# A change to a kernel

A Trainium2 kernel in Tile for eight cores. Each change is traced through the code before it is run; then its result is given, and at the end why.

## The kernel

This version passes the check below.

~~~python
import math
import concourse.bass as bass
from concourse import mybir
from concourse.masks import make_identity
AF = mybir.ActivationFunctionType
ALU = mybir.AluOpType
BF, F16, F32, I32, U32 = (
    mybir.dt.bfloat16,
    mybir.dt.float16,
    mybir.dt.float32,
    mybir.dt.int32,
    mybir.dt.uint32,
)
LAMBDA_INIT = 0.8 - 0.6 * math.exp(-0.3)
GROUPS = [list(range(8))]
L0_LIMIT = 68.0
L1_LIMIT = 78.0
F16_LIMIT = 3.0e7
def input_shard_spec():
    every = ("core_a", "core_b", "hbm")
    quad = ("core_b", "hbm")
    spec = {
        "L0_attn_X": ("core_a", None, None),
        "L0_attn_W_qkv": (None, quad),
        "L0_attn_W_out": (quad, None),
        "L1_attn_Wo": (None, every),
    }
    for n in ("Wq", "Wk", "Wv", "lambda_q1", "lambda_k1", "lambda_q2", "lambda_k2"):
        spec["L1_attn_" + n] = (every, None)
    return spec
def kernel(tc, ins, outs):
    nc = tc.nc
    V, S, G, T = nc.vector, nc.scalar, nc.gpsimd, nc.tensor
    out = outs[0]
    with (
        tc.tile_pool(name="cst", bufs=1) as cst,
        tc.tile_pool(name="ps", bufs=1, space=bass.MemoryType.PSUM) as ps,
    ):
        cur = {}
        def ptile(tag, shape, dt=F32):
            return ps.tile(shape, dt, name=tag, tag=tag, bufs=2)
        x = cst.tile([128, 8, 128], BF, name="x")
        xin = ins["L0_attn_X"][0].rearrange("(c p) f -> p c f", p=128)
        nc.sync.dma_start(out=x[:, 0:4, :], in_=xin[:, 0:4, :])
        nc.sync.dma_start(out=x[:, 4:8, :], in_=xin[:, 4:8, :])
        W = cst.tile([128, 768], BF, name="W")
        nc.scalar.dma_start(out=W[:], in_=ins["L0_attn_W_qkv"][:, :])
        Wo0 = cst.tile([128, 2, 128], BF, name="Wo0")
        nc.scalar.dma_start(out=Wo0[:], in_=ins["L0_attn_W_out"].rearrange("(j p) f -> p j f", p=128))
        pid_v = nc.vector.partition_id()
        b4 = nc.vector.snap((pid_v // 4) * 4)
        g2 = nc.vector.snap((pid_v % 4) * 2)
        rows = cst.tile([128, 128], BF, name="rows")
        G.memset(rows[:], 0.0)
        layout = [
            (0, 32, ins["L0_ffn_eb1"].rearrange("e (c p) -> (e c) p", p=128)),
            (32, 4, ins["L0_ffn_sb1"].rearrange("(c p) -> c p", p=128)),
            (36, 1, ins["L0_ffn_norm_weight"].rearrange("(c p) -> c p", p=128)),
            (37, 8, ins["L0_ffn_router_w"][:, :]),
            (45, 4, ins["L1_ffn_w1_s"].rearrange("(c p) -> c p", p=128)),
            (49, 4, ins["L1_ffn_w2_s"].rearrange("(c p) -> c p", p=128)),
            (53, 4, ins["L1_ffn_h1_s"].rearrange("(c p) -> c p", p=128)),
            (57, 4, ins["L1_ffn_h2_s"].rearrange("(c p) -> c p", p=128)),
            (61, 1, ins["L1_ffn_w3_s"].rearrange("(c p) -> c p", p=128)),
            (62, 2, ins["L1_attn_rms_scale"].rearrange("(c p) -> c p", p=128)),
            (64, 1, ins["L1_attn_lambda_q1"][:, :]),
            (65, 1, ins["L1_attn_lambda_k1"][:, :]),
            (66, 1, ins["L1_attn_lambda_q2"][:, :]),
            (67, 1, ins["L1_attn_lambda_k2"][:, :]),
        ]
        wq1 = cst.tile([128, 2, 128], BF, name="wq1")
        wk1 = cst.tile([128, 2, 128], BF, name="wk1")
        wv1 = cst.tile([128, 2, 128], BF, name="wv1")
        wo1 = cst.tile([128, 256], BF, name="wo1")
        nc.sync.dma_start(out=wq1[:], in_=ins["L1_attn_Wq"].rearrange("(j p) f -> p j f", p=128))
        nc.sync.dma_start(out=wk1[:], in_=ins["L1_attn_Wk"].rearrange("(j p) f -> p j f", p=128))
        nc.sync.dma_start(out=wv1[:], in_=ins["L1_attn_Wv"].rearrange("(j p) f -> p j f", p=128))
        nc.sync.dma_start(out=wo1[:], in_=ins["L1_attn_Wo"][:, :])
        for i, (r0, n, src) in enumerate(layout):
            nc.sync.dma_start(out=rows[r0 : r0 + n, :], in_=src)
        ew1 = cst.tile([128, 9, 512], BF, name="ew1")
        ew2 = cst.tile([128, 9, 4, 128], BF, name="ew2")
        nc.sync.dma_start(out=ew1[:, 0:8, :], in_=ins["L0_ffn_ew1"].rearrange("e d h -> d e h"))
        nc.sync.dma_start(out=ew1[:, 8, :], in_=ins["L0_ffn_sw1"][:, :])
        for e in range(8):
            nc.sync.dma_start(out=ew2[:, e], in_=ins["L0_ffn_ew2"][e].rearrange("(c p) o -> p c o", p=128))
        nc.sync.dma_start(out=ew2[:, 8], in_=ins["L0_ffn_sw2"].rearrange("(c p) o -> p c o", p=128))
        b2 = cst.tile([9, 128], BF, name="b2")
        nc.sync.dma_start(out=b2[0:8, :], in_=ins["L0_ffn_eb2"][:, :])
        nc.sync.dma_start(out=b2[8:9, :], in_=ins["L0_ffn_sb2"].rearrange("(c p) -> c p", p=128))
        w1n = cst.tile([128, 4, 128], BF, name="w1n")
        w2n = cst.tile([128, 4, 128], BF, name="w2n")
        h1n = cst.tile([128, 4, 512], BF, name="h1n")
        h2n = cst.tile([128, 4, 512], BF, name="h2n")
        w3n = cst.tile([128, 512], BF, name="w3n")
        nc.sync.dma_start(out=w1n[:], in_=ins["L1_ffn_w1_w"].rearrange("(c p) f -> p c f", p=128))
        nc.sync.dma_start(out=w2n[:], in_=ins["L1_ffn_w2_w"].rearrange("(c p) f -> p c f", p=128))
        nc.sync.dma_start(out=h1n[:], in_=ins["L1_ffn_h1_w"].rearrange("(c p) f -> p c f", p=128))
        nc.sync.dma_start(out=h2n[:], in_=ins["L1_ffn_h2_w"].rearrange("(c p) f -> p c f", p=128))
        nc.sync.dma_start(out=w3n[:], in_=ins["L1_ffn_w3_w"][:, :])
        id32 = cst.tile([128, 128], F32, name="id32")
        make_identity(nc, id32[:])
        idb = cst.tile([128, 128], BF, name="idb")
        idh = cst.tile([128, 128], F16, name="idh")
        V.tensor_copy(idb[:], id32[:])
        V.tensor_copy(idh[:], id32[:])
        ident = {F32: id32, BF: idb, F16: idh}
        ones32 = cst.tile([128, 128], F32, name="ones32")
        G.memset(ones32[:], 1.0)
        onesb = cst.tile([128, 1], BF, name="onesb")
        G.memset(onesb[:], 1.0)
        mhalf = cst.tile([128, 8], F32, name="mhalf")
        G.memset(mhalf[:], -0.5)
        bd = cst.tile([128, 128], F32, name="bd")
        G.memset(bd[:], 0.0)
        G.memset(bd[0:64, 0:64], 1.0)
        G.memset(bd[64:128, 64:128], 1.0)
        iota = cst.tile([128, 8], F32, name="iota")
        for e in range(8):
            G.memset(iota[:, e : e + 1], float(e))
        xo = cst.tile([128, 2, 128], BF, name="xo")
        V.tensor_copy(xo[:], x[:, bass.ds(g2, 2), :])
        def rsqrt_into(o, var, eps, n=1):
            t = cur["wk"].tile([128, 8], F32, name="rs_t")
            V.tensor_scalar(out=t[:, 0:n], in0=var, scalar1=1.0, scalar2=eps, op0=ALU.mult, op1=ALU.add)
            G.tensor_tensor(out=o, in0=t[:, 0:n], in1=mhalf[:, 0:n], op=ALU.pow)
        def stats(src, name):
            st = cur["wk"].tile([128, 6], F32, name="bst")
            V.bn_stats(st[:], src)
            mv = cur["wk"].tile([128, 2], F32, name=name)
            V.bn_aggr(mv[:], st[:])
            return mv
        pv = ptile("M", [128, 128], BF)
        T.transpose(pv[:], rows[:], idb[:])
        vec = cst.tile([128, 68], F32, name="vec")
        V.tensor_copy(vec[:], pv[:, 0:68])
        vecb = cst.tile([128, 36], BF, name="vecb")
        V.tensor_copy(vecb[:], pv[:, 0:36])
        nb1 = cst.tile([128, 36], F32, name="nb1")
        V.tensor_scalar(out=nb1[:], in0=vec[:, 0:36], scalar1=-1.0, scalar2=0.0, op0=ALU.mult, op1=ALU.add)
        gam = cst.tile([128, 2], F32, name="gam")
        gF = cst.tile([128, 1], F32, name="gF")
        def l0_guard():
            sq = cur["wk"].tile([128, 768], F32, name="sq", bufs=1)
            acc = cur["wk"].tile([128, 2], F32, name="sqacc")
            S.activation(sq[:], W[:], AF.Square, accum_out=acc[:, 0:1])
            S.activation(sq[:, 0:256], Wo0[:].rearrange("p a b -> p (a b)"), AF.Square, accum_out=acc[:, 1:2])
            pf = ptile("M", [128, 512])
            T.matmul(pf[:, 0:2], lhsT=ones32[:], rhs=acc[:], start=True, stop=True)
            f2 = cur["wk"].tile([128, 2], F32, name="f2")
            V.tensor_scalar(out=f2[:], in0=pf[:, 0:2], scalar1=1e17, scalar2=1.0, op0=ALU.min, op1=ALU.max)
            f1 = cur["wk"].tile([128, 1], F32, name="f1")
            V.tensor_tensor(out=f1[:], in0=f2[:, 0:1], in1=f2[:, 1:2], op=ALU.mult)
            V.tensor_scalar(out=gF[:], in0=f1[:], scalar1=F16_LIMIT, scalar2=0.0, op0=ALU.is_lt, op1=ALU.add)
            pg = ptile("O", [128, 4, 128])
            for p in range(2):
                for i in range(2):
                    w = W[:, p * 384 + i : (p + 1) * 384 : 3]
                    T.matmul(pg[:, 2 * p + i, :], lhsT=w, rhs=w, start=True, stop=True)
            gr = cur["wk"].tile([128, 4, 128], BF, name="gr", bufs=1)
            V.tensor_tensor(out=gr[:], in0=pg[:], in1=bd[:].unsqueeze(1).to_broadcast([128, 4, 128]), op=ALU.mult)
            pm = ptile("O", [128, 4, 128])
            for p in range(2):
                T.matmul(pm[:, p, :], lhsT=gr[:, 2 * p, :], rhs=gr[:, 2 * p + 1, :], start=True, stop=True)
                T.matmul(pm[:, 2 + p, :], lhsT=gr[:, 2 * p + 1, :], rhs=gr[:, 2 * p, :], start=True, stop=True)
            m = cur["wk"].tile([128, 4, 128], F32, name="gm", bufs=1)
            V.tensor_scalar(out=m[:], in0=pm[:], scalar1=1e16, scalar2=-1e16, op0=ALU.min, op1=ALU.max)
            pr = cur["wk"].tile([128, 2, 128], F32, name="gpr", bufs=1)
            V.tensor_tensor(out=pr[:], in0=m[:, 0:2, :], in1=m[:, 2:4, :], op=ALU.mult)
            rs = cur["wk"].tile([128, 2], F32, name="grs")
            V.tensor_reduce(out=rs[:], in_=pr[:], axis=mybir.AxisListType.X, op=ALU.add)
            pt = ptile("M", [128, 512])
            T.matmul(pt[:, 0:2], lhsT=bd[:], rhs=rs[:], start=True, stop=True)
            lim = (L0_LIMIT / (0.125 * 128.0)) ** 4
            V.tensor_scalar(out=gam[:], in0=pt[:, 0:2], scalar1=lim, scalar2=gF[:], op0=ALU.is_lt, op1=ALU.mult)
        def l0_head(DT):
            st = cur["st"].tile([128, 8, 6], F32, name="st0", tag="st0")
            mv = cur["st"].tile([128, 8, 2], F32, name="mv0", tag="mv0")
            rst = cur["st"].tile([128, 8], F32, name="rst0", tag="rst0")
            h = cur["st"].tile([128, 8, 128], DT, name="h0", tag="h0%s" % DT)
            hT = cur["st"].tile([128, 8, 128], DT, name="hT0", tag="hT0%s" % DT)
            for half in range(2):
                cs = range(4 * half, 4 * half + 4)
                sl = slice(4 * half, 4 * half + 4)
                for c in cs:
                    V.bn_stats(st[:, c, :], x[:, c, :])
                for c in cs:
                    V.bn_aggr(mv[:, c, :], st[:, c, :])
                rsqrt_into(rst[:, sl], mv[:, sl, 1], 1e-5, 4)
                pt = ptile("M", [128, 4, 128], DT)
                for c in cs:
                    V.tensor_scalar(out=h[:, c, :], in0=x[:, c, :], scalar1=mv[:, c, 0:1], scalar2=rst[:, c : c + 1], op0=ALU.subtract, op1=ALU.mult)
                    T.transpose(pt[:, c % 4, :], h[:, c, :], ident[DT][:])
                V.tensor_copy(hT[:, sl, :], pt[:])
            return hT
        def exchange(dst, src, pattern, kind):
            with tc.collective(replica_groups=GROUPS, shared_outs=[dst[:]], sems=1) as cc:
                (recv,) = cc.sems
                inc = cc.remote_dma_broadcast_einops(dst[:], src, remote_sem=recv, **{kind: pattern})
                cc.wait_inc(recv, inc, acquire=[dst[:]])
        def network(safe):
            D0 = F32 if safe else F16
            D1 = F32 if safe else BF
            sfx = "s" if safe else "f"
            hT = l0_head(D0)
            if safe:
                Wd = cur["st"].tile([128, 768], F32, name="W32")
                V.tensor_copy(Wd[:], W[:])
                Wod = cur["st"].tile([128, 2, 128], F32, name="Wo32")
                V.tensor_copy(Wod[:], Wo0[:])
            else:
                Wd, Wod = W, Wo0
            KT = [cur["st"].tile([128, 8, 128], D0, name="KT", tag="KT%d%s" % (p, sfx)) for p in range(2)]
            QT = [[cur["st"].tile([128, 4, 128], D0, name="QT", tag="QT%d%d%s" % (p, r, sfx)) for r in range(2)] for p in range(2)]
            Va = cur["st"].tile([128, 8, 4, 65], D0, name="Va", tag="Va" + sfx)
            G.memset(Va[:, :, :, 64:65], 1.0)
            hTr = hT[:].rearrange("d (g r) t -> d r g t", r=2)
            def scaled(o, i, g, eng):
                if safe:
                    V.tensor_copy(o, i)
                elif eng == "v":
                    V.tensor_scalar(out=o, in0=i, scalar1=g, scalar2=0.0, op0=ALU.mult, op1=ALU.add)
                else:
                    S.activation(o, i, AF.Copy, scale=g)
            def kproj(p):
                for half in range(2):
                    pk = ptile("M", [128, 4, 128])
                    T.matmul(pk[:], lhsT=Wd[:, p * 384 + 1 : (p + 1) * 384 : 3], rhs=hT[:, 4 * half : 4 * half + 4, :], start=True, stop=True)
                    scaled(KT[p][:, 4 * half : 4 * half + 4, :], pk[:], gF[:], "s" if half else "v")
            def qproj(p, r):
                pk = ptile("O", [128, 4, 128])
                T.matmul(pk[:], lhsT=Wd[:, p * 384 : (p + 1) * 384 : 3], rhs=hTr[:, r], start=True, stop=True)
                scaled(QT[p][r][:], pk[:], gam[:, p : p + 1], "s")
            def vproj(c2):
                pk = ptile("O", [128, 2, 256])
                for i in range(2):
                    T.matmul(pk[:, i, :], lhsT=hT[:, 2 * c2 + i, :], rhs=Wd[:, 2:768:3], start=True, stop=True)
                scaled(Va[:, 2 * c2 : 2 * c2 + 2, :, 0:64], pk[:].rearrange("p i (h d) -> p i h d", h=4), gF[:], "v" if c2 % 2 else "s")
            def attn0(p, r):
                On = cur["wk"].tile([128, 4, 128], D0, name="On", tag="On" + sfx)
                Os = [ptile("O", [128, 4, 65]) for j in range(2)]
                if not safe:
                    for c in range(8):
                        s = ptile("S", [128, 2, 512])
                        for j in range(2):
                            hs = slice(64 * j, 64 * j + 64)
                            T.matmul(s[:, j, :], lhsT=KT[p][hs, c, :], rhs=QT[p][r][hs], start=True, stop=True)
                        pt = cur["pp"].tile([128, 2, 512], BF, name="P0", tag="P", bufs=26)
                        S.activation(pt[:], s[:], AF.Exp, scale=0.125)
                        for j in range(2):
                            for g in range(4):
                                T.matmul(Os[j][:, g, :], lhsT=pt[:, j, g * 128 : (g + 1) * 128], rhs=Va[:, c, 2 * p + j, :],
                                         start=(c == 0 and g == 0), stop=(c == 7), skip_group_check=True)
                else:
                    for j in range(2):
                        hs = slice(64 * j, 64 * j + 64)
                        for g in range(4):
                            pT = safe_probs(lambda s, n: T.matmul(s[:, n, :], lhsT=QT[p][r][hs, g, :], rhs=KT[p][hs, 4 * n : 4 * n + 4, :], start=True, stop=True), 0.125)
                            for c in range(8):
                                T.matmul(Os[j][:, g, :], lhsT=pT[:, c, :], rhs=Va[:, c, 2 * p + j, :], start=(c == 0), stop=(c == 7))
                for j in range(2):
                    rl = cur["wk"].tile([128, 4], F32, name="rl0")
                    V.reciprocal(rl[:], Os[j][:, :, 64])
                    V.tensor_tensor(out=On[:, :, 64 * j : 64 * j + 64], in0=Os[j][:, :, 0:64], in1=rl[:].unsqueeze(2).to_broadcast([128, 4, 64]), op=ALU.mult)
                pt = ptile("M", [128, 4, 128], D0)
                for g in range(4):
                    T.transpose(pt[:, g, :], On[:, g, :], ident[D0][:])
                OT = cur["wk"].tile([128, 4, 128], D0, name="OT", tag="OT%d%s" % (p, sfx))
                V.tensor_copy(OT[:], pt[:])
                return OT
            def safe_probs(score, scale):
                s = ptile("S", [128, 2, 512])
                for n in range(2):
                    score(s, n)
                m = cur["wk"].tile([128, 1], F32, name="m")
                V.tensor_reduce(out=m[:], in_=s[:].rearrange("p a b -> p (a b)"), axis=mybir.AxisListType.X, op=ALU.max)
                nm = cur["wk"].tile([128, 1], F32, name="nm")
                V.tensor_scalar(out=nm[:], in0=m[:], scalar1=-scale, scalar2=0.0, op0=ALU.mult, op1=ALU.add)
                e = cur["wk"].tile([128, 8, 128], F32, name="e")
                S.activation(e[:].rearrange("p a b -> p (a b)"), s[:].rearrange("p a b -> p (a b)"), AF.Exp, scale=scale, bias=nm[:])
                pT = cur["wk"].tile([128, 8, 128], F32, name="pT")
                for n in range(2):
                    pt = ptile("M", [128, 4, 128])
                    for c in range(4):
                        T.transpose(pt[:, c, :], e[:, 4 * n + c, :], id32[:])
                    V.tensor_copy(pT[:, 4 * n : 4 * n + 4, :], pt[:])
                return pT
            def round0(r):
                OT = [attn0(p, r) for p in range(2)]
                po = ptile("M", [128, 4, 128])
                for g in range(4):
                    for p in range(2):
                        T.matmul(po[:, g, :], lhsT=OT[p][:, g, :], rhs=Wod[:, p, :], start=(p == 0), stop=(p == 1))
                snd = cur["wk"].tile([128, 8, 128], D0, name="snd", tag="snd" + sfx, bufs=1)
                G.memset(snd[:], 0.0)
                V.tensor_copy(snd[:, bass.ds(b4, 4), :], po[:])
                rcv = cur["wk"].tile([128, 8, 128], D0, name="rcv", tag="rcv" + sfx, bufs=1)
                exchange(rcv, snd[:], "R p S f -> S p R f", "rearrange")
                t2 = cur["wk"].tile([128, 4, 128], F32, name="t2", bufs=1)
                V.tensor_tensor(out=t2[:], in0=rcv[:, 0:4, :], in1=rcv[:, 4:8, :], op=ALU.add)
                V.tensor_tensor(out=t2[:, 0:2, :], in0=t2[:, 0:2, :], in1=t2[:, 2:4, :], op=ALU.add)
                o = cur["wk"].tile([128, 128], F32, name="o0")
                V.tensor_tensor(out=o[:], in0=t2[:, 0, :], in1=t2[:, 1, :], op=ALU.add)
                return o
            def residual(xin_, o, name):
                mv = stats(o, "mv_r")
                rs = cur["wk"].tile([128, 1], F32, name="rs_r")
                rsqrt_into(rs[:], mv[:, 1:2], 1e-5)
                t = cur["wk"].tile([128, 128], F32, name="ln_t")
                V.tensor_scalar(out=t[:], in0=o, scalar1=mv[:, 0:1], scalar2=rs[:], op0=ALU.subtract, op1=ALU.mult)
                xn = cur["wk"].tile([128, 128], F32, name=name)
                V.tensor_tensor(out=xn[:], in0=t[:], in1=xin_, op=ALU.add)
                return xn
            def ffn0(r, o):
                x1 = residual(xo[:, r, :], o[:], "x1")
                mv = stats(x1[:], "mv_n")
                rs = cur["wk"].tile([128, 1], F32, name="rs_n")
                t = cur["wk"].tile([128, 1], F32, name="rs_nt")
                V.tensor_scalar(out=t[:], in0=mv[:, 1:2], scalar1=1.0 + 1e-8, scalar2=1e-13, op0=ALU.mult, op1=ALU.add)
                G.tensor_tensor(out=rs[:], in0=t[:], in1=mhalf[:, 0:1], op=ALU.pow)
                n = cur["wk"].tile([128, 128], F32, name="n0")
                V.tensor_scalar(out=n[:], in0=x1[:], scalar1=mv[:, 0:1], scalar2=rs[:], op0=ALU.subtract, op1=ALU.mult)
                pn = ptile("M", [128, 512])
                T.transpose(pn[:, 0:128], n[:], id32[:])
                nTb = cur["wk"].tile([128, 128], BF, name="nTb")
                V.tensor_scalar(out=nTb[:], in0=pn[:, 0:128], scalar1=vec[:, 36:37], scalar2=0.0, op0=ALU.mult, op1=ALU.add)
                nT = cur["wk"].tile([128, 128], F32, name="nT")
                V.tensor_scalar(out=nT[:], in0=pn[:, 0:128], scalar1=vec[:, 36:37], scalar2=0.0, op0=ALU.mult, op1=ALU.add)
                pl = ptile("M", [128, 512])
                T.matmul(pl[:, 0:8], lhsT=nT[:], rhs=vec[:, 37:45], start=True, stop=True)
                z = cur["wk"].tile([128, 8], F32, name="z")
                V.tensor_scalar(out=z[:], in0=pl[:, 0:8], scalar1=-1.0, scalar2=80.0, op0=ALU.mult, op1=ALU.min)
                ez = cur["wk"].tile([128, 8], F32, name="ez")
                S.activation(ez[:], z[:], AF.Exp)
                pr = cur["wk"].tile([128, 8], F32, name="pr")
                V.tensor_scalar(out=pr[:], in0=ez[:], scalar1=1.0, scalar2=0.0, op0=ALU.add, op1=ALU.add)
                V.reciprocal(pr[:], pr[:])
                mx = cur["wk"].tile([128, 8], F32, name="mx")
                V.max(out=mx[:], in_=pr[:])
                ix = cur["wk"].tile([128, 8], U32, name="ix")
                V.max_index(out=ix[:], in_max=mx[:], in_values=pr[:])
                ixf = cur["wk"].tile([128, 2], F32, name="ixf")
                V.tensor_copy(ixf[:], ix[:, 0:2])
                sm = cur["wk"].tile([128, 1], F32, name="sm")
                V.tensor_tensor(out=sm[:], in0=mx[:, 0:1], in1=mx[:, 1:2], op=ALU.add)
                V.tensor_scalar(out=sm[:], in0=sm[:], scalar1=1e-6, scalar2=0.0, op0=ALU.add, op1=ALU.add)
                V.reciprocal(sm[:], sm[:])
                ws = cur["wk"].tile([128, 2], F32, name="ws")
                V.tensor_scalar(out=ws[:], in0=mx[:, 0:2], scalar1=sm[:], scalar2=0.0, op0=ALU.mult, op1=ALU.add)
                cb = cur["wk"].tile([128, 9], F32, name="cb")
                c2 = cur["wk"].tile([128, 8], F32, name="c2")
                G.memset(cb[:, 8:9], 1.0)
                V.tensor_scalar(out=c2[:], in0=iota[:], scalar1=ixf[:, 1:2], scalar2=ws[:, 1:2], op0=ALU.is_equal, op1=ALU.mult)
                V.tensor_scalar(out=cb[:, 0:8], in0=iota[:], scalar1=ixf[:, 0:1], scalar2=ws[:, 0:1], op0=ALU.is_equal, op1=ALU.mult)
                V.tensor_tensor(out=cb[:, 0:8], in0=cb[:, 0:8], in1=c2[:], op=ALU.add)
                pc = ptile("M", [128, 512])
                T.transpose(pc[0:9, 0:128], cb[:], id32[:])
                cT = cur["wk"].tile([9, 128], F32, name="cT")
                V.tensor_copy(cT[:], pc[0:9, 0:128])
                acc = None
                for e in range(9):
                    if e % 4 == 0:
                        eo = ptile("O", [128, 4, 128])
                    ph = ptile("M", [128, 4, 128])
                    for c in range(4):
                        T.matmul(ph[:, c, :], lhsT=ew1[:, e, c * 128 : (c + 1) * 128], rhs=nTb[:], start=True, stop=True)
                    hb = cur["wk"].tile([128, 4, 128], BF, name="hb", tag="hb", bufs=4)
                    V.tensor_tensor(out=hb[:], in0=ph[:], in1=nb1[:, 4 * e : 4 * e + 4].unsqueeze(2).to_broadcast([128, 4, 128]), op=ALU.max)
                    for c in range(4):
                        T.matmul(eo[:, e % 4, :], lhsT=hb[:, c, :], rhs=ew2[:, e, c, :], start=(c == 0), stop=(c == 3 and e < 8))
                    if e == 8:
                        T.matmul(eo[:, 0, :], lhsT=cT[:], rhs=cbias[:], start=False, stop=True)
                    na = cur["wk"].tile([128, 128], F32, name="facc", tag="facc", bufs=3)
                    if e == 0:
                        V.tensor_scalar(out=na[:], in0=eo[:, 0, :], scalar1=cb[:, 0:1], scalar2=0.0, op0=ALU.mult, op1=ALU.add)
                    else:
                        V.scalar_tensor_tensor(out=na[:], in0=eo[:, e % 4, :], scalar=cb[:, e : e + 1], in1=acc[:], op0=ALU.mult, op1=ALU.add)
                    acc = na
                x2 = residual(x1[:], acc[:], "x2%d" % r)
                mv = stats(x2[:], "mv_n")
                rs = cur["wk"].tile([128, 1], F32, name="rs_n")
                rsqrt_into(rs[:], mv[:, 1:2], 1e-5)
                src = cur["st"].tile([128, 2, 128], D1, name="src1", tag="src1%d%s" % (r, sfx))
                V.tensor_scalar(out=src[:, 0, :], in0=x2[:], scalar1=mv[:, 0:1], scalar2=rs[:], op0=ALU.subtract, op1=ALU.mult)
                pt = ptile("M", [128, 4, 128], D1)
                T.transpose(pt[:, 0, :], src[:, 0, :], ident[D1][:])
                V.tensor_copy(src[:, 1, :], pt[:, 0, :])
                dst = cur["wk"].tile([128, 8, 2, 128], D1, name="ag1", tag="ag1" + sfx, bufs=1)
                exchange(dst, src[:], "R p a f -> S p R a f", "repeat")
                hk = cur["st"].tile([128, 4, 129], D1, name="hk", tag="hk%d%s" % (r, sfx))
                hkT = cur["st"].tile([128, 4, 128], D1, name="hkT", tag="hkT%d%s" % (r, sfx))
                G.memset(hk[:, :, 128:129], 1.0)
                V.tensor_copy(hk[:, :, 0:128], dst[:, bass.ds(b4, 4), 0, :])
                V.tensor_copy(hkT[:], dst[:, bass.ds(b4, 4), 1, :])
                return x2, src, hk, hkT
            def maps(A, h):
                return A[:, h]
            def l1_q(r, src, com):
                q = []
                for mq in range(4):
                    pq = ptile("M", [128, 4, 128])
                    for i in range(4):
                        m = 4 * mq + i
                        T.matmul(pq[:, i, :], lhsT=com[:, m // 2, (m % 2) * 128 : (m % 2) * 128 + 128], rhs=src[:, 1, :], start=True, stop=True)
                    qt = cur["st"].tile([128, 4, 128], D1, name="q1", tag="q1%d%d%s" % (r, mq, sfx))
                    V.tensor_copy(qt[:], pq[:])
                    q.append(qt)
                return q
            sc1 = 1.0 / math.sqrt(128.0)
            def l1_probs(r, q, hkT, kb, oct_, P):
                for g in range(4):
                    s = ptile("S", [128, 2, 512])
                    for j in range(2):
                        T.matmul(s[:, j, :], lhsT=hkT[:, g, :], rhs=q[2 * oct_ + j][:], start=True, stop=True)
                    pt = cur["pp"].tile([128, 8, 128], BF, name="P1", tag="P", bufs=26)
                    S.activation(pt[:].rearrange("p a b -> p (a b)"), s[:].rearrange("p a b -> p (a b)"), AF.Exp, scale=sc1)
                    P[oct_, 4 * kb + g] = pt
            def l1_out(r, hks, hkTs, q, P, com, lam, x2):
                acc = None
                for oct_ in range(2):
                    Un = cur["wk"].tile([128, 4, 128], D1, name="Un", tag="Un" + sfx)
                    for hh in range(4):
                        h = 4 * oct_ + hh
                        U = ptile("O", [128, 2, 129])
                        for i in range(2):
                            if safe:
                                qm = q[h // 2][:, (2 * h + i) % 4, :]
                                pT = safe_probs(lambda s, n: T.matmul(s[:, n, :], lhsT=qm, rhs=hkTs[n][:], start=True, stop=True), sc1)
                            for c in range(8):
                                l = pT[:, c, :] if safe else P[oct_, c][:, 2 * hh + i, :]
                                T.matmul(U[:, i, :], lhsT=l, rhs=hks[c // 4][:, c % 4, :], start=(c == 0), stop=(c == 7))
                        rl = cur["wk"].tile([128, 2], F32, name="rl1")
                        V.reciprocal(rl[:], U[:, :, 128])
                        rl2 = cur["wk"].tile([128, 1], F32, name="rl2")
                        V.tensor_tensor(out=rl2[:], in0=rl[:, 1:2], in1=lam[:, h : h + 1], op=ALU.mult)
                        t = cur["wk"].tile([128, 128], F32, name="u2")
                        V.tensor_scalar(out=t[:], in0=U[:, 1, 0:128], scalar1=rl2[:], scalar2=0.0, op0=ALU.mult, op1=ALU.add)
                        V.scalar_tensor_tensor(out=Un[:, hh, :], in0=U[:, 0, 0:128], scalar=rl[:, 0:1], in1=t[:], op0=ALU.mult, op1=ALU.subtract)
                    pt = ptile("M", [128, 4, 128], D1)
                    for hh in range(4):
                        T.transpose(pt[:, hh, :], Un[:, hh, :], ident[D1][:])
                    UT = cur["wk"].tile([128, 4, 128], D1, name="UT", tag="UT" + sfx)
                    V.tensor_copy(UT[:], pt[:])
                    pg = ptile("M", [128, 4, 128])
                    for hh in range(4):
                        T.matmul(pg[:, hh, :], lhsT=com[:, 4 * oct_ + hh, 256:384], rhs=UT[:, hh, :], start=True, stop=True)
                    TU = cur["wk"].tile([128, 4, 128], D1, name="TU", tag="TU" + sfx)
                    V.tensor_tensor(out=TU[:], in0=pg[:], in1=UT[:], op=ALU.mult)
                    pm = ptile("M", [128, 512])
                    one = ones32[:, 0:1] if safe else onesb[:]
                    for hh in range(4):
                        T.matmul(pm[:, hh : hh + 1], lhsT=TU[:, hh, :], rhs=one, start=True, stop=True)
                    ms = cur["wk"].tile([128, 4], F32, name="ms")
                    V.tensor_scalar(out=ms[:], in0=pm[:, 0:4], scalar1=1.0 / 256.0, scalar2=1e-5, op0=ALU.mult, op1=ALU.add)
                    rr = cur["wk"].tile([128, 4], F32, name="rr")
                    G.tensor_tensor(out=rr[:], in0=ms[:], in1=mhalf[:, 0:4], op=ALU.pow)
                    pb = ptile("M", [128, 4, 128])
                    for hh in range(4):
                        T.matmul(pb[:, hh, :], lhsT=UT[:, hh, :], rhs=com[:, 4 * oct_ + hh, 384:512], start=True, stop=True)
                    for hh in range(4):
                        na = cur["wk"].tile([128, 128], F32, name="facc", tag="facc", bufs=3)
                        if acc is None:
                            V.tensor_scalar(out=na[:], in0=pb[:, hh, :], scalar1=rr[:, hh : hh + 1], scalar2=0.0, op0=ALU.mult, op1=ALU.add)
                        else:
                            V.scalar_tensor_tensor(out=na[:], in0=pb[:, hh, :], scalar=rr[:, hh : hh + 1], in1=acc[:], op0=ALU.mult, op1=ALU.add)
                        acc = na
                return residual(x2[:], acc[:], "x3")
            def ffn1(r, x3):
                mv = stats(x3[:], "mv_n")
                rs = cur["wk"].tile([128, 1], F32, name="rs_n")
                rsqrt_into(rs[:], mv[:, 1:2], 1e-5)
                h3 = cur["wk"].tile([128, 128], BF, name="h3")
                V.tensor_scalar(out=h3[:], in0=x3[:], scalar1=mv[:, 0:1], scalar2=rs[:], op0=ALU.subtract, op1=ALU.mult)
                pt = ptile("M", [128, 4, 128], BF)
                T.transpose(pt[:, 0, :], h3[:], idb[:])
                h3T = cur["wk"].tile([128, 128], BF, name="h3T")
                V.tensor_copy(h3T[:], pt[:, 0, :])
                pa = ptile("M", [128, 4, 128])
                pc = ptile("M", [128, 4, 128])
                for c in range(4):
                    T.matmul(pa[:, c, :], lhsT=w1T[:, c * 128 : (c + 1) * 128], rhs=h3T[:], start=True, stop=True)
                for c in range(4):
                    T.matmul(pc[:, c, :], lhsT=w2T[:, c * 128 : (c + 1) * 128], rhs=h3T[:], start=True, stop=True)
                th = cur["wk"].tile([128, 4, 128], F32, name="th", bufs=1)
                S.activation(th[:], pa[:], AF.Tanh, scale=0.5)
                gg = cur["wk"].tile([128, 4, 128], F32, name="gg", bufs=1)
                V.scalar_tensor_tensor(out=gg[:], in0=th[:], scalar=1.0, in1=pa[:], op0=ALU.add, op1=ALU.mult)
                hb = cur["wk"].tile([128, 4, 128], BF, name="hb1")
                V.scalar_tensor_tensor(out=hb[:], in0=gg[:], scalar=0.5, in1=pc[:], op0=ALU.mult, op1=ALU.mult)
                for wT in (h1T, h2T):
                    pa = ptile("M", [128, 4, 128])
                    for oc in range(4):
                        for ic in range(4):
                            T.matmul(pa[:, oc, :], lhsT=wT[:, ic, oc * 128 : (oc + 1) * 128], rhs=hb[:, ic, :], start=(ic == 0), stop=(ic == 3))
                    hb = cur["wk"].tile([128, 4, 128], BF, name="hb2")
                    S.activation(hb[:], pa[:], AF.Gelu)
                po = ptile("M", [128, 512])
                for ic in range(4):
                    T.matmul(po[:, 0:128], lhsT=hb[:, ic, :], rhs=w3T[:, ic, :], start=(ic == 0), stop=(ic == 3))
                mv = stats(po[:, 0:128], "mv_r")
                rs = cur["wk"].tile([128, 1], F32, name="rs_r")
                rsqrt_into(rs[:], mv[:, 1:2], 1e-5)
                t = cur["wk"].tile([128, 128], F32, name="ln_t")
                V.tensor_scalar(out=t[:], in0=po[:, 0:128], scalar1=mv[:, 0:1], scalar2=rs[:], op0=ALU.subtract, op1=ALU.mult)
                x4 = cur["wk"].tile([128, 128], BF, name="x4")
                V.tensor_tensor(out=x4[:], in0=t[:], in1=x3[:], op=ALU.add)
                fin = cur["wk"].tile([128, 8, 128], BF, name="fin", bufs=1)
                exchange(fin, x4[:], "R p f -> S p R f", "repeat")
                nc.sync.dma_start(out=out.rearrange("b (g k p) f -> k p (b g) f", k=2, p=128)[r], in_=fin[:])
            if not safe:
                l0_guard()
            kproj(0)
            qproj(0, 0)
            for c2 in range(4):
                vproj(c2)
            kproj(1)
            qproj(1, 0)
            qproj(0, 1)
            qproj(1, 1)
            o = [None, None]
            o[0] = round0(0)
            if not safe:
                prep_ffn0()
            com, lam = prep_l1(safe)
            b = [None, None]
            b[0] = ffn0(0, o[0])
            o[1] = round0(1)
            if not safe:
                prep_ffn1()
            q = [None, None]
            P = [{}, {}]
            q[0] = l1_q(0, b[0][1], com)
            if not safe:
                for oct_ in range(2):
                    l1_probs(0, q[0], b[0][3], 0, oct_, P[0])
            b[1] = ffn0(1, o[1])
            hks, hkTs = (b[0][2], b[1][2]), (b[0][3], b[1][3])
            q[1] = l1_q(1, b[1][1], com)
            for r in range(2):
                if not safe:
                    for oct_ in range(2):
                        for kb in range(r == 0, 2):
                            l1_probs(r, q[r], hkTs[kb], int(kb), oct_, P[r])
            for r in range(2):
                x3 = l1_out(r, hks, hkTs, q[r], P[r], com, lam, b[r][0])
                ffn1(r, x3)
        cbias = cst.tile([9, 128], F32, name="cbias")
        def prep_ffn0():
            z = cst.tile([128, 36, 9], BF, name="zb")
            G.memset(z[:], 0.0)
            for e in range(9):
                G.tensor_copy(z[:, 4 * e : 4 * e + 4, e], vecb[:, 4 * e : 4 * e + 4])
            pb = ptile("M", [128, 512])
            for e in range(9):
                for c in range(4):
                    T.matmul(pb[0:9, 0:128], lhsT=z[:, 4 * e + c, :], rhs=ew2[:, e, c, :], start=(e == 0 and c == 0), stop=(e == 8 and c == 3))
            V.tensor_tensor(out=cbias[:], in0=pb[0:9, 0:128], in1=b2[:], op=ALU.add)
        flag = {}
        def prep_l1(safe):
            D1 = F32 if safe else BF
            sfx = "s" if safe else "f"
            NW = 514 if safe else 520
            cs = cur["st"].tile([128, NW], D1, name="cs", tag="cs" + sfx)
            if safe:
                wq = cur["st"].tile([128, 2, 128], F32, name="wq32")
                wk_ = cur["st"].tile([128, 2, 128], F32, name="wk32")
                wv = cur["st"].tile([128, 2, 128], F32, name="wv32")
                wo = cur["st"].tile([128, 256], F32, name="wo32")
                for d, s in ((wq, wq1), (wk_, wk1), (wv, wv1), (wo, wo1)):
                    V.tensor_copy(d[:], s[:])
            else:
                wq, wk_, wv, wo = wq1, wk1, wv1, wo1
            idn = ident[D1]
            pw = ptile("M", [128, 4, 128], D1)
            for e in range(2):
                T.transpose(pw[:, e, :], wo[:, e * 128 : (e + 1) * 128], idn[:])
            rsc = cur["wk"].tile([128, 2], F32, name="rsc")
            V.tensor_scalar(out=rsc[:], in0=vec[:, 62:64], scalar1=1.0 - LAMBDA_INIT, scalar2=0.0, op0=ALU.mult, op1=ALU.add)
            woT = cur["wk"].tile([128, 2, 128], D1, name="woT", tag="woT" + sfx, bufs=1)
            V.tensor_tensor(out=woT[:], in0=pw[:, 0:2, :], in1=rsc[:].unsqueeze(2).to_broadcast([128, 2, 128]), op=ALU.mult)
            pa = ptile("M", [128, 4, 128])
            for m in range(2):
                T.matmul(pa[:, m, :], lhsT=wq[:, m, :], rhs=wk_[:, m, :], start=True, stop=True)
            for e in range(2):
                T.matmul(pa[:, 2, :], lhsT=wv[:, e, :], rhs=wv[:, e, :], start=(e == 0), stop=(e == 1))
            for e in range(2):
                T.matmul(pa[:, 3, :], lhsT=wv[:, e, :], rhs=woT[:, e, :], start=(e == 0), stop=(e == 1))
            V.tensor_copy(cs[:, 256:512], pa[:, 2:4, :].rearrange("p a b -> p (a b)"))
            ll = cur["wk"].tile([128, 2], F32, name="ll")
            V.tensor_tensor(out=ll[:], in0=vec[:, 64:68:2], in1=vec[:, 65:68:2], op=ALU.mult)
            pl = ptile("M", [128, 512])
            T.matmul(pl[:, 0:2], lhsT=ones32[:], rhs=ll[:], start=True, stop=True)
            le = cur["wk"].tile([128, 2], F32, name="le")
            V.tensor_scalar(out=le[:], in0=pl[:, 0:2], scalar1=38.0, scalar2=0.0, op0=ALU.min, op1=ALU.add)
            ex = cur["wk"].tile([128, 2], F32, name="lex")
            S.activation(ex[:], le[:], AF.Exp)
            tail = cs[:, 512:514] if safe else cs[:, 512:516].bitcast(F32)
            V.tensor_scalar(out=tail[:, 0:1], in0=ex[:, 0:1], scalar1=ex[:, 1:2], scalar2=LAMBDA_INIT, op0=ALU.subtract, op1=ALU.add)
            if safe:
                V.tensor_copy(cs[:, 0:256], pa[:, 0:2, :].rearrange("p a b -> p (a b)"))
            else:
                a = cur["wk"].tile([128, 2, 128], BF, name="A", bufs=1)
                V.tensor_scalar(out=a[:], in0=pa[:, 0:2, :], scalar1=500.0, scalar2=-500.0, op0=ALU.min, op1=ALU.max)
                pn = ptile("M", [128, 4, 128])
                for m in range(2):
                    T.matmul(pn[:, m, :], lhsT=a[:, m, :], rhs=a[:, m, :], start=True, stop=True)
                n1 = cur["wk"].tile([128, 2, 128], BF, name="N1", bufs=1)
                V.tensor_copy(n1[:], pn[:, 0:2, :])
                pn2 = ptile("M", [128, 4, 128])
                for m in range(2):
                    T.matmul(pn2[:, m, :], lhsT=n1[:, m, :], rhs=n1[:, m, :], start=True, stop=True)
                n2 = cur["wk"].tile([128, 2, 128], F32, name="N2", bufs=1)
                V.tensor_copy(n2[:], pn2[:, 0:2, :])
                n3 = cur["wk"].tile([128, 2, 128], F32, name="N3", bufs=1)
                V.tensor_tensor(out=n3[:], in0=n2[:], in1=n2[:], op=ALU.mult)
                rs = cur["wk"].tile([128, 2], F32, name="grs1")
                V.tensor_reduce(out=rs[:], in_=n3[:], axis=mybir.AxisListType.X, op=ALU.add)
                pt = ptile("M", [128, 512])
                T.matmul(pt[:, 0:2], lhsT=ones32[:], rhs=rs[:], start=True, stop=True)
                g1 = cur["wk"].tile([128, 2], F32, name="g1")
                lim = (L1_LIMIT / (128.0 / math.sqrt(128.0))) ** 8
                V.tensor_scalar(out=g1[:], in0=pt[:, 0:2], scalar1=lim, scalar2=0.0, op0=ALU.is_lt, op1=ALU.add)
                V.tensor_tensor(out=cs[:, 0:256].rearrange("p (a b) -> p a b", a=2), in0=a[:], in1=g1[:].unsqueeze(2).to_broadcast([128, 2, 128]), op=ALU.mult)
                ok = cur["wk"].tile([128, 2], F32, name="ok")
                V.tensor_tensor(out=ok[:], in0=gam[:], in1=g1[:], op=ALU.mult)
                V.tensor_tensor(out=tail[:, 1:2], in0=ok[:, 0:1], in1=ok[:, 1:2], op=ALU.mult)
                G.memset(cs[:, 516:520], 0.0)
            com = cur["st"].tile([128, 8, NW], D1, name="com", tag="com" + sfx)
            exchange(com, cs[:], "R p f -> S p R f", "repeat")
            lam = cur["st"].tile([128, 8], F32, name="lam", tag="lam" + sfx)
            tails = com[:, :, 512:514] if safe else com[:, :, 512:516].bitcast(F32)
            V.tensor_copy(lam[:], tails[:, :, 0])
            if not safe:
                oks = cur["wk"].tile([128, 8], F32, name="oks")
                V.tensor_copy(oks[:], tails[:, :, 1])
                om = cur["wk"].tile([128, 1], F32, name="om")
                V.tensor_reduce(out=om[:], in_=oks[:], axis=mybir.AxisListType.X, op=ALU.min)
                pt = ptile("M", [128, 512])
                T.matmul(pt[0:1, 0:1], lhsT=om[:], rhs=ones32[:, 0:1], start=True, stop=True)
                fi = cst.tile([1, 1], I32, name="fi")
                V.tensor_scalar(out=fi[:], in0=pt[0:1, 0:1], scalar1=127.5, scalar2=0.0, op0=ALU.is_lt, op1=ALU.add)
                flag["t"] = fi
            return com, lam
        w1T = cst.tile([128, 512], BF, name="w1T")
        w2T = cst.tile([128, 512], BF, name="w2T")
        h1T = cst.tile([128, 4, 512], BF, name="h1T")
        h2T = cst.tile([128, 4, 512], BF, name="h2T")
        w3T = cst.tile([128, 4, 128], BF, name="w3T")
        def prep_ffn1():
            for n, c0, k, dst in ((w1n, 45, 4, w1T), (w2n, 49, 4, w2T)):
                sc = cur["wk"].tile([128, 4, 128], BF, name="wsc")
                G.tensor_tensor(out=sc[:], in0=n[:], in1=vec[:, c0 : c0 + 4].unsqueeze(2).to_broadcast([128, 4, 128]), op=ALU.mult)
                pt = ptile("M", [128, 4, 128], BF)
                for c in range(4):
                    T.transpose(pt[:, c, :], sc[:, c, :], idb[:])
                V.tensor_copy(dst[:], pt[:].rearrange("p a b -> p (a b)"))
            for n, c0, dst in ((h1n, 53, h1T), (h2n, 57, h2T)):
                for oc in range(4):
                    sc = cur["wk"].tile([128, 4, 128], BF, name="wsc")
                    G.tensor_scalar(out=sc[:].rearrange("p a b -> p (a b)"), in0=n[:, oc, :], scalar1=vec[:, c0 + oc : c0 + oc + 1], scalar2=0.0, op0=ALU.mult, op1=ALU.add)
                    pt = ptile("M", [128, 4, 128], BF)
                    for ic in range(4):
                        T.transpose(pt[:, ic, :], sc[:, ic, :], idb[:])
                    V.tensor_copy(dst[:, :, oc * 128 : (oc + 1) * 128], pt[:])
            sc = cur["wk"].tile([128, 4, 128], BF, name="wsc")
            G.tensor_scalar(out=sc[:].rearrange("p a b -> p (a b)"), in0=w3n[:], scalar1=vec[:, 61:62], scalar2=0.0, op0=ALU.mult, op1=ALU.add)
            pt = ptile("M", [128, 4, 128], BF)
            for ic in range(4):
                T.transpose(pt[:, ic, :], sc[:, ic, :], idb[:])
            V.tensor_copy(w3T[:], pt[:])
        with (
            tc.tile_pool(name="fst", bufs=1) as cur["st"],
            tc.tile_pool(name="fwk", bufs=2) as cur["wk"],
            tc.tile_pool(name="fpp", bufs=1) as cur["pp"],
        ):
            network(False)
        v = nc.values_load(flag["t"][0:1, 0:1], min_val=0, max_val=1)
        with tc.If(v != 0):
            with (
                tc.tile_pool(name="sst", bufs=1) as cur["st"],
                tc.tile_pool(name="swk", bufs=1) as cur["wk"],
            ):
                network(True)
~~~

## The check

Each version is built for the chip and then run in the instruction-level simulator with its race detector on. The run must end, and the outputs must be finite and agree with the reference within bounds. A version can fail by a data race, a semaphore race, a deadlock, NaN or inf, wrong values, a read of memory that it has not written, or a refusal by the build. The simulator fills memory that was never written with NaN and refuses most reads of bytes that still belong to an earlier tile. Tile gives a tile its slot at its first write; tiles of one tag take their slots in the order in which the code first writes them, while other ready work may be reordered; a deadlock over slots is found when the kernel is built.

## Change 1, to the kernel above

~~~diff
--- before.py
+++ after.py
@@ -13,8 +13,8 @@
 )
 LAMBDA_INIT = 0.8 - 0.6 * math.exp(-0.3)
 GROUPS = [list(range(8))]
-L0_LIMIT = 68.0
-L1_LIMIT = 78.0
+L0_LIMIT = 6.0
+L1_LIMIT = 7.0
 F16_LIMIT = 3.0e7
 def input_shard_spec():
     every = ("core_a", "core_b", "hbm")
@@ -597,6 +597,7 @@
             tail = cs[:, 512:514] if safe else cs[:, 512:516].bitcast(F32)
             V.tensor_scalar(out=tail[:, 0:1], in0=ex[:, 0:1], scalar1=ex[:, 1:2], scalar2=LAMBDA_INIT, op0=ALU.subtract, op1=ALU.add)
             if safe:
+                G.memset(cs[:, 513:514], 0.0)
                 V.tensor_copy(cs[:, 0:256], pa[:, 0:2, :].rearrange("p a b -> p (a b)"))
             else:
                 a = cur["wk"].tile([128, 2, 128], BF, name="A", bufs=1)
~~~

### Trace

1. Hunk 1 lowers `L0_LIMIT` from 68.0 to 6.0 and `L1_LIMIT` from 78.0 to 7.0. It alters only the immediates `lim` in `l0_guard` and in `prep_l1(False)`, which feed `gam`, `g1`, `ok` and the flag `fi`. Hunk 2 adds `G.memset(cs[:, 513:514], 0.0)` on the safe branch of `prep_l1`. It touches one fp32 column of tag "css", shape [128, 514]. No pool, tag, shape or semaphore is new.

2. New constants. L0: 0.125 * 128 = 16, (6/16)^4 = 0.0198, formerly (68/16)^4 = 326. L1: 128/sqrt(128) = 11.31, (7/11.31)^8 is about 0.0215, formerly about 5.1e6. Both are positive finite immediates, legal for `ALU.is_lt`. A compare gives 0 or 1.

3. Which way does the flag go? `om` is the minimum over eight cores' `ok`. The matmul with `ones32[:, 0:1]` sums 128 copies: 128 if all pass, 0 if any core fails. `is_lt 127.5` makes `fi` 0 or 1. The weights' sizes are not printed, so either is possible, but tighter limits make `fi` = 1 likely. Then `tc.If(v != 0)` runs `network(True)`, so that path must be traced as executed code.

4. Does a failing guard upset the fast pass? With `gam` = 0, `QT` is 0, scores are 0, exp gives 1, and the `Va` ones column gives a denominator of 1024. With `g1` = 0 the first 256 columns of `cs` are 0, so `q` is 0 and exp is again 1. Everything stays finite. The fast result is wrong but provisional.

5. Can cores disagree on the branch and strand an exchange? Every core receives all eight `cs` tails through `exchange(com, ...)`, and takes the same min. All eight hold the same `fi`; the collectives inside the If find all partners.

6. Safe `cs`, column by column. 0:256 come from `pa[:, 0:2, :]`, 256:512 from `pa[:, 2:4, :]`, and 512 from `tail[:, 0:1]`. Column 513 is written by nothing else on this path, yet `exchange(com, cs[:], ...)` reads all 514. Before the change an executed safe path would have sent unwritten bytes. The memset supplies exactly that column, ahead of the exchange in code. It is on GpSimd into SBUF, which is legal, and disjoint from the VectorE writes. Tile orders it before the broadcast.

7. Other first reads in the safe path. `Va` has 0:64 from `vproj` and column 64 from a memset. `hk` has 0:128 copied and 128 memset. `snd` is wholly memset, then four slots are overwritten. `Wd` and `Wod` are copied from `W` and `Wo0`. `cbias`, `w1T` to `w3T`, `vec` and `nb1` live in `cst`, filled by the fast pass before the If. `cur["pp"]` is a closed pool, but its users `l1_probs` and the fast half of `attn0` are skipped. No gap.

8. Do operand types match? `KT`, `QT`, `Va`, `pT`, `OT`, `Wod` are all F32; `com` and `src` are F32 with D1; `TU` meets `ones32`. `ffn0` and `ffn1` use BF on both sides. Transposes use `ident[D]` with a PSUM tile of the same dtype.

9. PSUM groups. In safe `attn0`, `Os[j][:, g, :]` runs c = 0..7 with start at c = 0. Group g = 0 is finished before g = 1's start. The Trainium skill says a first matmul clears bits over the bank, not data, so g = 0's finished 65 columns survive. `U[:, i, :]` runs likewise, i = 0 then i = 1. Banks: M, O, S have two slots each; S is [128, 2, 512] fp32, two banks, so 2+2+4 = 8.

10. Safe values. In `attn0` the lambda yields scores [query, key]; `e` subtracts the row maximum; `pT[:, c, :]` is [key, query] for chunk c, paired with `Va[:, c, ...]`. First c = 0, middle c = 4 (n = 1), last c = 7 agree. In `l1_out`, h = 5, i = 1 gives m = 11: `q[2]` slot 11 % 4 = 3, matching `(2*h + i) % 4`. Keys from `hkTs[n]` chunk g pair with `hks[c // 4][:, c % 4]`. The lambdas are called at once, so late binding does no harm.

11. Slots with `swk` bufs=1: the safe body was already built, and a one-column memset adds no tile, so slot waits are unchanged. `e` and `pT` are consumed before their next writes. `hb2`'s second write follows the matmuls that read the first.

12. Output order. Both passes write `out` on `nc.sync`. Queue order alone would not order completion, per the Trainium skill; Tile's access tracking must put a wait between the two. Its treatment of the DRAM output across an If is not printed and stays a residual risk, as does the remote ready signalling inside the If.

13. Weighing: no certain fault. The riskiest new access is the broadcast of safe `cs`, closed by `G.memset(cs[:, 513:514], 0.0)`. The change appears to drive the fp32 fallback, which traces as correct; if the guards still pass, the fast result stands. The forecast is a pass.

Verdict before the run: it passes the check (chance of passing: 80 in 100).

### Result

The version passed the check.

## Why change 1 passed

A near version read memory that it had not written, or went out of bounds:

~~~text
concourse.bass_interp.WorkerFailure: Worker process crashed during simulation: 1 (exit code 1), 2 (exit code 1), 3 (exit code 1), 4 (exit code 1), 5 (exit code 1), 6 (exit code 1), 7 (exit code 1), 8 (exit code 1)
Worker 1 raised RuntimeError: Attempt to read data for sbuf tensor cs_3109 (id: 526) accessed memory that's potentially conflicting with
- q1_1592 (line 405, id: 277)
(The other workers' errors are in this 
~~~

From that version to this one:

~~~diff
--- before.py
+++ after.py
@@ -598,4 +598,5 @@
             V.tensor_scalar(out=tail[:, 0:1], in0=ex[:, 0:1], scalar1=ex[:, 1:2], scalar2=LAMBDA_INIT, op0=ALU.subtract, op1=ALU.add)
             if safe:
+                G.memset(cs[:, 513:514], 0.0)
                 V.tensor_copy(cs[:, 0:256], pa[:, 0:2, :].rearrange("p a b -> p (a b)"))
             else:
~~~

The place most likely to break is the safe `cs`, shape [128, 514]. On that path column 512 comes from `tail[:, 0:1]`, columns 256:512 and 0:256 from the two `V.tensor_copy` calls, and column 513 only from the added `G.memset(cs[:, 513:514], 0.0)`. The line that writes `tail[:, 1:2]` stands in the `else` arm. Yet `exchange(com, cs[:], "R p f -> S p R f", "repeat")` sends all 514 columns.

The near version differs by that memset alone. Its run stopped on a read of a `cs` tensor whose bytes were "potentially conflicting with" `q1`, a tile of the fast pass. The pool `sst` opens after `fst` has closed, so its space can overlay old tiles; the unwritten column still counted as `q1`'s. The message does not print the column, but a memset of column 513 alone removes the refusal. The rule that decides is the checker's: it refuses most reads of bytes still belonging to an earlier tile, and this broadcast's read of `cs` is one of them.

All eight workers crashed, and the one error printed, worker 1's, names a `cs` that conflicts with an earlier tile `q1`. The fast `cs` comes before every `q1` in the code, so this is the safe one, and the fallback ran in the near version. The same limits stand here, so the same guards send this version into it, and the check passed with its values. The kernel with 68.0 and 78.0 has the same gap; what protected it there was likely that the flag stayed 0 and the arm was not entered.

The trace in hindsight. The forecast was right. Step 6 decided it: it listed the columns of the safe `cs`, found 513 without a writer, and named the line that fills it. Step 2's ratios recount correctly: 0.0198, 326, about 0.0215 and about 5.1e6. Step 9's bank total of 8 also holds.

Step 3 left the flag's direction at "likely"; the near version's failure on the safe `cs` settles that the fallback runs. The doubts left open in step 12, about `out` being written by both passes and about exchanges inside the If, are settled for the checker by this pass, not for the chip (not run). Step 11's statement that the safe body was already built rests on the passing kernel's build.

Step 3's sum is false against the code. `gam` comes from `T.matmul(pt[:, 0:2], lhsT=bd[:], rhs=rs[:], start=True, stop=True)` with a block-diagonal `bd`, so it can differ between partitions 0:64 and 64:128, and the sum can also be 64 when a core fails. The test against 127.5 still gives 1 then, so the conclusion holds. Two slips alter nothing: `vec` and `nb1` in step 7 are filled before the fast pass, not by it, and step 8 passes over the matmuls of `ffn0` that are fp32 on both sides (`nT` with `vec`, `cT` with `cbias`).

To carry over. When a change makes a formerly idle fallback run, list for each tile sent whole which line on that branch writes every column, since a column written only in the other arm leaves bytes of a closed pool's tile to be read.
